# A change to a kernel

A Trainium2 kernel in raw Bass. Each change is traced through the code before it is run; then its result is given, and at the end why.

## The inputs

From the reference program:

~~~python
kernel_name = 'mk_xattn_ffn_d1_seqx_r8_2634f3'
~~~

The reference program's inputs, by name, type and shape:

~~~text
x: float32 [32, 56, 256]
ctx_2048: float32 [32, 1500, 256]
mask_BxS2_bf1: bool [32, 1500]
L0_xattn_Wq: float32 [256, 256]
L0_xattn_Wk: float32 [256, 64]
L0_xattn_Wv: float32 [256, 64]
L0_xattn_Wo: float32 [256, 256]
L0_ffn_gate_w: float32 [256, 32]
L0_ffn_wg: float32 [32, 256, 96]
L0_ffn_wu: float32 [32, 256, 96]
L0_ffn_wd: float32 [32, 96, 256]
L0_ffn_sg: float32 [256, 192]
L0_ffn_su: float32 [256, 192]
L0_ffn_sd: float32 [192, 256]
~~~

## The kernel

This version passes the check below. Parts that the changes do not touch are left out, as marked.

~~~python
from contextlib import ExitStack
import numpy as np
import concourse.bass as bass
from concourse import mybir
F32 = mybir.dt.float32
BF16 = mybir.dt.bfloat16
U8 = mybir.dt.uint8
F32R = mybir.dt.float32r
ALU = mybir.AluOpType
ACT = mybir.ActivationFunctionType
AX_X = mybir.AxisListType.X
B, NQ, D = 32, 56, 256
NK = 1500
G, J, DH = 4, 4, 16
H = G * J
T = B * NQ
NT = T // 128
BLK = 448
NBLK = T // BLK
E, TOPK, FE, FS = 32, 6, 96, 192
HID = E * FE + FS
NH = -(-HID // 128)
HP = NH * 128
EPS = 1e-5
THIRD = [(0, 512), (512, 512), (1024, NK - 1024)]
CHUNK = [(c, min(128, NK - c)) for c in range(0, NK, 128)]
NC = len(CHUNK)
QH = H * NQ
TQ = 2 * NQ
NU = 3 * 2 * G
def batch_order():
    cost = {"st": 36, "pv": 41, "kv": 86, "vt": 22, "last": 41, "mx": 15, "qb": 0, "o": 0}
    work = []
    for c in range(NC):
        if c == NC - 1:
            work.append(("mx",))
        work.append(("st", c))
        if c == 0:
            work += [("last",), ("o", 0), ("vt", 2)]
        if c in (2, 3, 4):
            work.append(("o", c - 1))
        if c == 5:
            work.append(("qb",))
        if c in KV_STEPS:
            work.append(("kv", KV_STEPS.index(c), 0))
        if c:
            work.append(("pv", c - 1))
        if c in KV_STEPS:
            work.append(("kv", KV_STEPS.index(c), 1))
        if c in (4, 8):
            work.append(("vt", c // 4 - 1))
    last = sum(cost[w[0]] for w in work) - UNITS_END
    order, done, n = [], 0, 0
    for w in work:
        order.append(w)
        done += cost[w[0]]
        burst = 0
        while n < NU and burst < UNITS_BURST and done >= UNITS_BEGIN + (last - UNITS_BEGIN) * n / (NU - 1):
            order.append(("u", n))
            n += 1
            burst += 1
    assert n == NU
    return order
UNITS_BEGIN, UNITS_END, UNITS_BURST = 80, 330, 2
KV_STEPS = (2, 6, 10)
ORDER = batch_order()
NBAND = 6
BANDS = NBAND * DH
EXTRA = BANDS
MASKROW = EXTRA + 12
ROWS = MASKROW + 1
MASKED = -2.0 ** 100
VSTEPS = [1, 2, 4]
UP = list(range(16, 32)) * 2
CREDIT = 2
def _dram_in(nc, name, shape, dt):
    return nc.dram_tensor(name, shape, dt, kind="ExternalInput").ap()
def build(nc, x_nat, x_tr, ctx_tr, mask, w_q, w_kv, w_o, gate_w, w_moe, c_ident, c_identb, c_krows,
          c_qrows, c_sel, out_tr):
    ctx = ExitStack()
    with ctx:
        def sb(name, shape, dt, scope=ctx):
            return scope.enter_context(nc.sbuf_tensor(name, shape, dt))
        def sem(name):
            return ctx.enter_context(nc.semaphore(name))
        ident = sb("ident", [128, 128], F32)
        identb = sb("identb", [128, 128], BF16)
        wq = sb("wq", [128, 2, D], F32)
        wkv = sb("wkv", [128, 2, 128], F32)
        wo = sb("wo", [128, J, D], F32)
        gate = sb("gate", [128, 2, E], F32)
        resid = sb("resid", [128, 2, T], F32)
# ... lines 93 to 100 left out
        att = ExitStack()
        qst = sb("qst", [ROWS, H, T], BF16, att)
        kvin = [sb(f"kvin{p}", [128, 2, NK], F32, att) for p in range(2)]
        kst = [sb(f"kst{p}", [ROWS, G, NK], BF16, att) for p in range(2)]
        kvf = [sb(f"kvf{p}", [128, 512], F32, att) for p in range(2)]
        kparts = [sb(f"kparts{p}", [64, 3, 512], BF16, att) for p in range(2)]
# ... lines 107 to 109 left out
        qs = [sb(f"qs{p}", [ROWS, QH], BF16, att) for p in range(2)]
        qb = [sb(f"qb{p}", [ROWS, QH], BF16, att) for p in range(2)]
        zero = sb("zero", [ROWS, 1], BF16, att)
# ... lines 113 to 115 left out
        nparts = sb("nparts", [TQ, 2 * G, 3], BF16, att)
        maskin = probs[0][:, :].bitcast(U8)[0:B, 0:NK]
        maskb = probs[1][:, :].bitcast(BF16)[0:B, 0:NK]
        qparts = sb("qparts", [128, 3, T], BF16, att)
        qf = [sb(f"qf{p}", [128, BLK], F32, att) for p in range(2)]
        qres = sb("qres", [128, BLK], F32, att)
        ssum, srec = (qf[p][:, 0:224] for p in range(2))
        attn_flat = attn[:, :, :].rearrange("p j t -> p (j t)")
        xnat = attn_flat[:, 0:NT * D].rearrange("p (n d) -> p n d", d=D)
        xnT = attn_flat[:, NT * D:NT * D + 2 * T].rearrange("p (h t) -> p h t", h=2)
        att.close()
        wmoe = sb("wmoe", [128, NH, 6, 128], F32)
        assert NH * 6 * 128 * 4 <= H * T * 2 + 2 * 2 * NK * 4
        x1nat, x2T = xnat, xnT
# ... lines 130 to 146 left out
        stp = [ctx.enter_context(nc.psum_tensor(f"stp{p}", [128, 2, 512], F32)) for p in range(2)]
        sbk = [ctx.enter_context(nc.psum_tensor(f"sbk{p}", [128, 512], F32)) for p in range(2)]
        obk = ctx.enter_context(nc.psum_tensor("obk", [128, 512], F32))
        misc = ctx.enter_context(nc.psum_tensor("misc", [128, 512], F32))
        sbkb = sbk[0][:, :].bitcast(BF16)
        qbank = [stp[0][:, 0, :], stp[0][:, 1, :], stp[1][:, 0, :], stp[1][:, 1, :]]
        k_parts = nc.dram_tensor("k_parts", (2, NBAND, DH * G, NK), BF16, kind="Internal").ap()
        q_parts = nc.dram_tensor("q_parts", (2, NBAND, 128, T), BF16, kind="Internal").ap()
        mask_bias = nc.dram_tensor("mask_bias", (B, NK), BF16, kind="Internal").ap()
        x_in = sem("x_in")
        small_in = sem("small_in")
        mask_in = sem("mask_in")
        rows_in = sem("rows_in")
        mask_cut = sem("mask_cut")
        mask_out = sem("mask_out")
# ... lines 162 to 165 left out
        xn_done = sem("xn_done")
        xt_ready = sem("xt_ready")
        xt_done = sem("xt_done")
        q_ready = sem("q_ready")
        q_out = sem("q_out")
        q_cut = sem("q_cut")
        qw_done = sem("qw_done")
        qst_in = sem("qst_in")
        kvin_in = [sem("kvin_in0"), sem("kvin_in1")]
        kv_ready = sem("kv_ready")
        kv_out = sem("kv_out")
        k_cut = sem("k_cut")
        kw_done = sem("kw_done")
        kst_in = [sem(f"kst_in{t}") for t in range(3)]
        vt_ready = sem("vt_ready")
        v_done = sem("v_done")
        s_ready = sem("s_ready")
# ... lines 183 to 185 left out
        qs_done = sem("qs_done")
        qb_done = sem("qb_done")
        qmax_done = sem("qmax_done")
        st_ready = sem("st_ready")
# ... lines 190 to 203 left out
        NWP = 4
        WP = [(n * NH // NWP, (n + 1) * NH // NWP) for n in range(NWP)]
# ... lines 206 to 214 left out
        out_done = sem("out_done")
        out_sent = sem("out_sent")
        block = ctx.enter_context(nc.Block())
        def over_batches(eng, part):
            part(-2, -1, 0, now=False, nxt=False, kv=True, end=False)
            part(-1, -1, 1, now=False, nxt=True, kv=True, end=False)
            part(0, 0, 0, now=True, nxt=True, kv=True, end=False)
            part(1, 0, 1, now=True, nxt=True, kv=True, end=True)
            with eng.Fori(1, B // 2 - 1) as i:
                for p in range(2):
                    part(2 * i + p, i, p, now=True, nxt=True, kv=True, end=True)
            part(B - 2, B // 2 - 1, 0, now=True, nxt=True, kv=False, end=True)
            part(B - 1, B // 2 - 1, 1, now=True, nxt=False, kv=False, end=True)
            part(B, B // 2, 0, now=False, nxt=False, kv=False, end=True)
        def included(now, nxt, kv, end):
            has = {"st": now, "pv": now, "u": nxt, "qb": nxt, "mx": nxt, "kv": kv, "last": end, "o": end}
            return [w for w in ORDER if (nxt if w == ("vt", 2) else kv if w[0] == "vt" else has[w[0]])]
        def wait_weights(eng, k):
            for n, (a, _) in enumerate(WP):
                if k == a:
                    eng.wait_ge(w_in[n], 16)
        @block.sync
        def _(sync):
            sync.dma_start(xnat, x_nat.rearrange("(n p) d -> p n d", p=128)).then_inc(x_in, 16)
            for dst, src in [(ident[:, :], c_ident), (identb[:, :], c_identb),
                             (wq[:, :, :], w_q.rearrange("(h p) n -> p h n", p=128)),
                             (wkv[:, :, :], w_kv.rearrange("(h p) n -> p h n", p=128)),
                             (wo[:, :, :], w_o), (gate[:, :, :], gate_w.rearrange("(h p) n -> p h n", p=128)),
                             (resid[:, :, :], x_tr.rearrange("(h p) t -> p h t", p=128))]:
                sync.dma_start(dst, src).then_inc(small_in, 16)
            for p in range(2):
                sync.dma_start(kvin[p][:, :, :], ctx_tr[p].rearrange("(h p) k -> p h k", p=128)) \
                    .then_inc(kvin_in[p], 16)
            sync.dma_start(maskin, mask).then_inc(mask_in, 16)
            for p in range(2):
                sync.dma_start(kst[p][EXTRA:MASKROW, :, :], c_krows).then_inc(rows_in, 16)
            sync.dma_start(qst[EXTRA:ROWS, :, :], c_qrows).then_inc(rows_in, 16)
            sync.wait_ge(mask_cut, 1)
            sync.dma_start(mask_bias, maskb).then_inc(mask_out, 16)
            sync.wait_ge(mask_out, 16)
            for m in range(2):
                sync.wait_ge(q_cut, 4 * NBLK * (m + 1))
                for band, part, n in [(0, 0, 3), (3, 1, 2), (5, 2, 1)]:
                    sync.dma_start(q_parts[m, band:band + n].rearrange("b r t -> r b t"),
                                   qparts[:, part:part + 1, :].to_broadcast([128, n, T])).then_inc(qw_done, 16)
                sync.wait_ge(qw_done, 48 * (m + 1))
                sync.dma_start(qst[0:BANDS, m * 8:m * 8 + 8, :],
                               q_parts[m].rearrange("b (d h) t -> (b d) h t", h=8)).then_inc(qst_in, 16)
            def part(b, i, p, now, nxt, kv, end):
                if nxt and kv:
                    sync.wait_ge(kv_ready, 3 * (b + 2))
                    load_ctx(b + 3, (p + 3) % 2)
                for t in range(3 if kv else 0):
                    k0, ks = THIRD[t]
                    k = 3 * (b + 2) + t
                    sync.wait_ge(k_cut, 3 * k + 3)
                    for band, m in [(0, 3), (3, 2), (5, 1)]:
                        if now and m == 1:
                            sync.wait_ge(st_ready, NC * b + 4 * t + 4)
                        sync.dma_start(k_parts[p, band:band + m, :, k0:k0 + ks].rearrange("b r k -> r b k"),
                                       kparts[(p + t) % 2][:, 0:m, 0:ks]).then_inc(kw_done, 16)
                    sync.wait_ge(kw_done, 48 * (k + 1))
                    sync.dma_start(kst[p][0:BANDS, :, k0:k0 + ks],
                                   k_parts[p, :, :, k0:k0 + ks].rearrange("b (d g) k -> (b d) g k", g=G)) \
                        .then_inc(kst_in[t], 16)
                    sync.dma_start(kst[p][MASKROW:ROWS, :, k0:k0 + ks],
                                   row(mask_bias, b + 2)[:, k0:k0 + ks].unsqueeze(1).to_broadcast([1, G, ks])) \
                        .then_inc(kst_in[t], 16)
            def row(a, r):
                return a[bass.ds(r, 1), :]
            def load_ctx(r, n):
                src = ctx_tr[bass.ds(r, 1)].rearrange("o (h p) k -> p (o h) k", p=128)
                sync.dma_start(kvin[n][:, :, :], src).then_inc(kvin_in[n], 16)
            over_batches(sync, part)
            sync.wait_ge(qs_done, B)
            sync.wait_ge(kv_ready, 3 * B)
            sync.wait_ge(kvin_in[0], 16 * (B // 2 + 1))
# ... lines 292 to 302 left out
        def _(pe):
            def turn(src, n, banks, ready, before, base):
                pe.wait_ge(before, base + 2 * n + 2)
                if n >= 2:
                    pe.wait_ge(xt_done, base // 2 + n - 1)
                for a in range(2):
                    for h in range(2):
                        mm = pe.transpose(banks[n % 2][:, h * 256 + a * 128:h * 256 + a * 128 + 128],
                                          src[:, 2 * n + a, h * 128:h * 128 + 128], ident[:, :])
                mm.then_inc(ready, 1)
            pe.wait_ge(small_in, 16 * 7)
            for n in range(NT // 2):
                turn(xnat, n, sbk, xt_ready, xn_done, 0)
            pe.wait_ge(xt_done, NT // 2)
            for m in range(2):
                for t in range(NBLK):
                    if m:
                        pe.wait_ge(q_out, NBLK * (m - 1) + t + 1)
                    for h in range(2):
                        mm = pe.matmul(qbank[t][:, 0:BLK], wq[:, h, m * 128:m * 128 + 128],
                                       xnT[:, h, bass.ds(t * BLK, BLK)], start=(h == 0), stop=(h == 1))
                    mm.then_inc(q_ready, 1)
            def scores(b, p, c):
                k0, ks = CHUNK[c]
                if c == 0:
                    pe.wait_ge(qmax_done, b + 1)
                pe.wait_ge(exp_done, NC * b + c - 1 + CREDIT)
                for g in range(G):
                    mm = pe.matmul(stp[c % 2][0:ks, g // 2, (g % 2) * 224:(g % 2) * 224 + 224],
                                   kst[p][:, g, k0:k0 + ks], qb[p][:, g * 224:g * 224 + 224], start=True, stop=True)
                mm.then_inc(st_ready, 1)
            def values(b, p, c):
                ks = CHUNK[c][1]
                if c == 0:
                    pe.wait_ge(o_done, b + 1)
                if c % 4 == 0:
                    pe.wait_ge(v_done, 4 * b + VSTEPS[c // 4])
                pe.wait_ge(exp_done, NC * b + c + 1 + CREDIT)
                for g in range(G):
                    mm = pe.matmul(obk[32 * g:32 * g + 32, 0:224], vaug[p][0:ks, c, g, :],
                                   probs[c % 2][0:ks, g * 224:g * 224 + 224], start=(c == 0), stop=(c == NC - 1))
                if c == NC - 1:
                    mm.then_inc(pv_ready, 1)
            def unit(b, n, u):
                t, q = divmod(u, 2 * G)
                k0, ks = THIRD[t]
                if q == 0:
                    pe.wait_ge(kst_in[t], 32 * (b + 1))
                if u == 0:
                    pe.wait_ge(qs_done, b + 1)
                if u >= 2 or not isinstance(b, int) or b > 0:
                    pe.wait_ge(max_done, NU * b + u - 1)
                pe.matmul(sbk[u % 2][0:TQ, 0:ks], qs[n][:, q * TQ:q * TQ + TQ],
                          kst[n][:, q // 2, k0:k0 + ks], start=True, stop=True).then_inc(s_ready, 1)
            def project(b, i, p, t, h):
                k0, ks = THIRD[t]
                if h == 0:
                    if not isinstance(b, int) or b or t:
                        pe.wait_ge(v_done, 4 * b + (VSTEPS[t - 1] if t else 0))
                    if t == 0:
                        pe.wait_ge(kvin_in[p], 16 * (i + 1))
                mm = pe.matmul(misc[:, 0:ks], wkv[:, h, :], kvin[p][:, h, k0:k0 + ks], start=(h == 0), stop=(h == 1))
                if h == 1:
                    mm.then_inc(kv_ready, 1)
            def turn_v(b, p, t):
                pe.wait_ge(kv_out, 2 * (3 * b + t) + 2)
                for a in range(4):
                    ks = CHUNK[4 * t + a][1]
                    mm = pe.transpose(misc[0:ks, a * 128:a * 128 + 128],
                                      kvf[(p + t) % 2][:, a * 128:a * 128 + ks], ident[:, :])
                mm.then_inc(vt_ready, 1)
            def turn_max(b):
                pe.wait_ge(nmax_step, 5 * (b + 1))
                for q in range(2 * G):
                    mm = pe.transpose(sbkb[EXTRA:EXTRA + 3, q * TQ:q * TQ + TQ], nparts[:, q, :],
                                      identb[0:TQ, 0:TQ])
                mm.then_inc(nmaxT_ready, 1)
            def part(b, i, p, now, nxt, kv, end):
                for w in included(now, nxt, kv, end):
                    if w[0] == "st":
                        scores(b, p, w[1])
                    elif w[0] == "pv":
                        values(b, p, w[1])
                    elif w[0] == "u":
                        unit(b + 1, (p + 1) % 2, w[1])
                    elif w[0] == "kv":
                        project(b + 2, i + 1, p, w[1], w[2])
                    elif w[0] == "vt" and w[1] == 2:
                        turn_v(b + 1, (p + 1) % 2, 2)
                    elif w[0] == "vt":
                        turn_v(b + 2, p, w[1])
                    elif w[0] == "mx":
                        turn_max(b + 1)
                    elif w[0] == "last":
                        values(b - 1, (p + 1) % 2, NC - 1)
            pe.wait_ge(q_out, 2 * NBLK)
            pe.wait_ge(rows_in, 48)
            over_batches(pe, part)
            for t in range(NBLK):
# ... lines 402 to 437 left out
            PARTS = [(0, 0), (0, 1), (1, 0)]
# ... lines 439 to 470 left out
        def _(act):
            act.wait_ge(ones_set, 1)
            for n in range(CREDIT):
                nc.scalar.activation(warm[:, n:n + 1], warm[:, n:n + 1], ACT.Exp).then_inc(exp_done, 1)
            act.wait_ge(var_done, 1)
            nc.scalar.activation(std[:, :], var[:, :], ACT.Sqrt).then_inc(std_done, 1)
            for n in range(NT // 2):
                act.wait_ge(xt_ready, n + 1)
                nc.scalar.copy(xnT[:, :, n * 256:n * 256 + 256],
                               sbk[n % 2][:, :].rearrange("p (h t) -> p h t", h=2)).then_inc(xt_done, 1)
            for k in range(2 * NBLK):
                act.wait_ge(q_ready, k + 1)
                if k >= 2:
                    act.wait_ge(q_cut, 4 * (k - 1))
                nc.scalar.mul(qf[k % 2][:, :], qbank[k % NBLK][:, 0:BLK], DH ** -0.5).then_inc(q_out, 1)
            def take_v(b, p, t):
                act.wait_ge(vt_ready, 3 * b + t + 1)
                for a, z, ks in ([(0, 4, 128)] if t < 2 else [(0, 3, 128), (3, 4, CHUNK[-1][1])]):
                    nc.scalar.copy(vaug[p][0:ks, 4 * t + a:4 * t + z, :, 0:DH],
                                          misc[0:ks, :].rearrange("k (c w g d) -> k c w g d", w=2, g=G, d=DH)
                                          [:, a:z, 1]).then_inc(v_done, 1)
            def part(b, i, p, now, nxt, kv, end):
                for w in included(now, nxt, kv, end):
                    if w[0] == "st":
                        c = w[1]
                        ks = CHUNK[c][1]
                        act.wait_ge(st_ready, NC * b + c + 1)
                        nc.scalar.activation(probs[c % 2][0:ks, :].rearrange("k (a n) -> k a n", a=2),
                                             stp[c % 2][0:ks, :, 0:448], ACT.Exp).then_inc(exp_done, 1)
                    elif w[0] == "vt" and w[1] == 2:
                        take_v(b + 1, (p + 1) % 2, 2)
                    elif w[0] == "vt":
                        take_v(b + 2, p, w[1])
                    elif w[0] == "kv" and w[2] == 1:
                        t = w[1]
                        k = 3 * (b + 2) + t
                        n = (p + t) % 2
                        ts = THIRD[t][1]
                        act.wait_ge(kv_ready, k + 1)
                        if not isinstance(k, int) or k >= 2:
                            act.wait_ge(vt_ready, k - 1)
                            act.wait_ge(k_cut, 3 * (k - 1))
                            act.wait_ge(kw_done, 48 * (k - 1))
                        nc.scalar.copy(kparts[n][:, 0, 0:ts], misc[0:64, 0:ts]).then_inc(kv_out, 1)
                        nc.scalar.copy(kvf[n][:, 0:ts], misc[:, 0:ts]).then_inc(kv_out, 1)
            act.wait_ge(ones_set, 4)
            over_batches(act, part)
            for n in range(NT // 2):
                act.wait_ge(x1t_ready, n + 1)
                nc.scalar.copy(x1nat[:, 2 * n:2 * n + 2, :],
                               sbk[n % 2][:, :].rearrange("p (a d) -> p a d", a=2)).then_inc(x1_done, 1)
            act.wait_ge(var_done, 2)
            nc.scalar.activation(std[:, :], var[:, :], ACT.Sqrt).then_inc(std_done, 1)
            for n in range(NT // 2):
                act.wait_ge(xt_ready, NT // 2 + n + 1)
                nc.scalar.copy(x2p[0][:, :, n * 256:n * 256 + 256],
                               sbk[n % 2][:, :].rearrange("p (h t) -> p h t", h=2)).then_inc(x2_high, 1)
                nc.scalar.copy(x2T[:, :, n * 256:n * 256 + 256],
                               sbk[n % 2][:, :].rearrange("p (h t) -> p h t", h=2)).then_inc(xt_done, 1)
# ... lines 530 to 532 left out
            def cut_gu(k):
                nc.scalar.copy(wgup[k % 2][0][:, :, :], wmoe[:, k, 0:4, :]).then_inc(gu_cut[0], 1)
            def cut_d(k):
                nc.scalar.copy(wdp[k % 2][0][:, :, :], wmoe[:, k, 4:6, :]).then_inc(d_cut[0], 1)
# ... lines 537 to 549 left out
            with act.Fori(1, NBLK) as t:
                tiles(t, False)
            act.wait_ge(down_done, NH * NBLK - 2)
            cut_d(NH - 1)
        @block.gpsimd
        def _(pool):
            nc.gpsimd.memset(warm[:, :], 0.0).then_inc(ones_set, 1)
            nc.gpsimd.memset(zero[:, :], 0.0).then_inc(ones_set, 1)
            for n in range(2):
                nc.gpsimd.memset(vaug[n][:, :, :, DH:32], 1.0).then_inc(ones_set, 1)
            def part(b, i, p, now, nxt, kv, end):
                for t in range(3 if kv else 0):
                    k = 3 * (b + 2) + t
                    n = (p + t) % 2
                    ts = THIRD[t][1]
                    pool.wait_ge(kv_out, 2 * k + 2)
                    if not (isinstance(k, int) and k == 0):
                        pool.wait_ge(k_cut, 3 * k)
                    nc.gpsimd.tensor_tensor(kres[:, 0:ts], kvf[n][0:64, 0:ts], kparts[n][:, 0, 0:ts],
                                            ALU.subtract).then_inc(k_cut, 1)
                    nc.gpsimd.tensor_tensor(kparts[n][:, 1, 0:ts], kvf[n][0:64, 0:ts], kparts[n][:, 0, 0:ts],
                                            ALU.subtract).then_inc(k_cut, 1)
                    pool.wait_ge(k_cut, 3 * k + 2)
                    nc.gpsimd.tensor_tensor(kparts[n][:, 2, 0:ts], kres[:, 0:ts], kparts[n][:, 1, 0:ts],
                                            ALU.subtract).then_inc(k_cut, 1)
                    if t != 1:
                        continue
                    if now:
                        pool.wait_ge(st_ready, NC * b + 1)
                        pool.wait_ge(qb_done, b + 1)
                    pool.wait_ge(ones_set, 4)
                    pool.wait_ge(rows_in, 48)
                    pool.wait_ge(qst_in, 32)
                    q = qst[:, :, bass.ds((b + 2) * NQ, NQ)]
                    nc.gpsimd.tensor_tensor(qs[p][:, :].rearrange("r (h q) -> r h q", h=H), q,
                                            zero[:, :].unsqueeze(2).to_broadcast([ROWS, H, NQ]), ALU.add) \
                        .then_inc(qs_done, 1)
            over_batches(pool, part)
            for n in range(NT // 2):
                pool.wait_ge(xt_done, NT // 2 + n + 1)
                c = slice(n * 256, n * 256 + 256)
                nc.gpsimd.tensor_tensor(x2p[1][:, :, c], x2T[:, :, c], x2p[0][:, :, c], ALU.subtract) \
                    .then_inc(x2_cut, 1)
            def cut_gu(s, k):
                pool.wait_ge(gu_cut[0], s + 1)
                nc.gpsimd.tensor_tensor(wgup[k % 2][1][:, :, :], wmoe[:, k, 0:4, :], wgup[k % 2][0][:, :, :],
                                        ALU.subtract).then_inc(gu_cut[1], 1)
            def cut_d(s, k):
                pool.wait_ge(d_cut[0], s + 1)
                nc.gpsimd.tensor_tensor(wdp[k % 2][1][:, :, :], wmoe[:, k, 4:6, :], wdp[k % 2][0][:, :, :],
                                        ALU.subtract).then_inc(d_cut[1], 1)
# ... lines 601 to 616 left out
        def _(dve):
            step = [0]
            def own(ins):
                ins.then_inc(vec, 1)
                step[0] += 1
                return step[0]
# ... lines 623 to 625 left out
            def layer_norm(x, turn):
                for n in range(NT):
                    last = own(nc.vector.bn_stats(stats[:, n, :], x[:, n, :]))
                dve.wait_ge(vec, last)
                for n in range(NT):
                    last = own(nc.vector.bn_aggr(mv[:, n, :], stats[:, n, :]))
                dve.wait_ge(vec, last)
                nc.vector.tensor_scalar(var[:, :], mv[:, :, 1], EPS, None, ALU.add).then_inc(var_done, 1)
                dve.wait_ge(std_done, turn)
                dve.wait_ge(vec, own(nc.vector.reciprocal(rstd[:, :], std[:, :])))
                dve.wait_ge(vec, own(nc.vector.tensor_tensor(newt[:, :], rstd[:, :], rstd[:, :], ALU.mult)))
                dve.wait_ge(vec, own(nc.vector.tensor_tensor(newt[:, :], newt[:, :], var[:, :], ALU.mult)))
                dve.wait_ge(vec, own(nc.vector.tensor_scalar(newt[:, :], newt[:, :], -0.5, 1.5, ALU.mult, ALU.add)))
                dve.wait_ge(vec, own(nc.vector.tensor_tensor(rstd[:, :], rstd[:, :], newt[:, :], ALU.mult)))
                for n in range(NT):
                    nc.vector.tensor_scalar(x[:, n, :], x[:, n, :], mv[:, n, 0:1], rstd[:, n:n + 1],
                                            ALU.subtract, ALU.mult).then_inc(xn_done, 1)
            dve.wait_ge(x_in, 16)
            layer_norm(xnat, 1)
            for k in range(2 * NBLK):
                m, t = divmod(k, NBLK)
                c = slice(t * BLK, t * BLK + BLK)
                dve.wait_ge(q_out, k + 1)
                if m and t == 0:
                    dve.wait_ge(qw_done, 48)
                nc.vector.tensor_copy(qparts[:, 0, c], qf[k % 2][:, :]).then_inc(q_cut, 1)
                dve.wait_ge(q_cut, 4 * k + 1)
                nc.vector.tensor_tensor(qres[:, :], qf[k % 2][:, :], qparts[:, 0, c], ALU.subtract).then_inc(q_cut, 1)
                dve.wait_ge(q_cut, 4 * k + 2)
                nc.vector.tensor_copy(qparts[:, 1, c], qres[:, :]).then_inc(q_cut, 1)
                dve.wait_ge(q_cut, 4 * k + 3)
                nc.vector.tensor_tensor(qparts[:, 2, c], qres[:, :], qparts[:, 1, c], ALU.subtract).then_inc(q_cut, 1)
                dve.wait_ge(q_cut, 4 * k + 4)
            nc.vector.memset(nmax[:, :], 0.0).then_inc(o_done, 1)
            dve.wait_ge(o_done, 1)
            def minus_max(b, p):
                dve.wait_ge(max_done, NU * (b + 1))
                nc.vector.tensor_reduce(nmax[:, :], maxp[:, :, :], AX_X, ALU.max, negate=True) \
                    .then_inc(nmax_step, 1)
                dve.wait_ge(nmax_step, 5 * b + 1)
                nc.vector.tensor_copy(nparts[:, :, 0], nmax[:, :]).then_inc(nmax_step, 1)
                dve.wait_ge(nmax_step, 5 * b + 2)
                nc.vector.tensor_tensor(nres[:, :], nmax[:, :], nparts[:, :, 0], ALU.subtract) \
                    .then_inc(nmax_step, 1)
                dve.wait_ge(nmax_step, 5 * b + 3)
                nc.vector.tensor_copy(nparts[:, :, 1], nres[:, :]).then_inc(nmax_step, 1)
                dve.wait_ge(nmax_step, 5 * b + 4)
                nc.vector.tensor_tensor(nparts[:, :, 2], nres[:, :], nparts[:, :, 1], ALU.subtract) \
                    .then_inc(nmax_step, 1)
                dve.wait_ge(nmaxT_ready, b + 1)
                dve.wait_ge(qb_done, b + 1)
                nc.vector.tensor_copy(qb[p][EXTRA:EXTRA + 3, :], sbkb[EXTRA:EXTRA + 3, 0:QH]) \
                    .then_inc(qmax_done, 1)
            def finish(b, n):
                if n == 0:
                    dve.wait_ge(pv_ready, b + 1)
                    nc.vector.tensor_copy(attn[:, :, bass.ds(b * NQ, NQ)],
                                          obk[:, 0:224].rearrange("p (j q) -> p j q", j=J)).then_inc(norm_step, 1)
                    nc.vector.stream_shuffle(ssum, obk[:, 0:224], UP).then_inc(o_done, 1)
                elif n < 3:
                    if n == 1:
                        dve.wait_ge(o_done, b + 2)
                    c = slice((n - 1) * 112, n * 112)
                    nc.vector.reciprocal(srec[:, c], ssum[:, c]).then_inc(norm_step, 1)
                else:
                    o = attn[:, :, bass.ds(b * NQ, NQ)]
                    dve.wait_ge(norm_step, 4 * b + 3)
                    nc.vector.tensor_tensor(o, o, srec.rearrange("p (j q) -> p j q", j=J), ALU.mult) \
                        .then_inc(norm_step, 1)
            def part(b, i, p, now, nxt, kv, end):
                bn = b + 1
                for w in included(now, nxt, kv, end):
                    if w[0] == "u":
                        t, q = divmod(w[1], 2 * G)
                        dve.wait_ge(s_ready, NU * bn + w[1] + 1)
                        nc.vector.tensor_reduce(maxp[:, q, t:t + 1], sbk[w[1] % 2][0:TQ, 0:THIRD[t][1]], AX_X,
                                                ALU.max).then_inc(max_done, 1)
                    elif w[0] == "qb":
                        dve.wait_ge(qs_done, bn + 1)
                        if now:
                            dve.wait_ge(st_ready, NC * b + 1)
                        nc.vector.tensor_copy(qb[(p + 1) % 2][:, :], qs[(p + 1) % 2][:, :]).then_inc(qb_done, 1)
                    elif w[0] == "mx":
                        minus_max(bn, (p + 1) % 2)
                    elif w[0] == "o":
                        finish(b - 1, w[1])
            over_batches(dve, part)
            for t in range(NBLK):
                dve.wait_ge(y_ready, t + 1)
                r = resid[:, :, bass.ds(t * BLK, BLK)]
                nc.vector.tensor_tensor(r, r, stp[t % 2][:, :, 0:BLK], ALU.add).then_inc(res_done, 1)
            dve.wait_ge(x1_done, NT // 2)
            layer_norm(x1nat, 2)
# ... lines 719 to 808 left out
def kernel(x, ctx_2048, mask_BxS2_bf1, L0_xattn_Wq, L0_xattn_Wk, L0_xattn_Wv, L0_xattn_Wo, L0_ffn_gate_w,
# ... lines 810 to 812 left out
    def f(a):
        return np.asarray(a)
    def wide(routed, shared):
        a = np.concatenate([f(routed).transpose(1, 0, 2).reshape(D, E * FE), f(shared)], 1)
        return np.pad(a, ((0, 0), (0, HP - HID)))
    x2 = f(x).reshape(T, D)
    wq = f(L0_xattn_Wq).reshape(D, 2, 8, DH).transpose(0, 1, 3, 2).reshape(D, D)
    wk = f(L0_xattn_Wk).reshape(D, G, DH).transpose(0, 2, 1).reshape(D, G * DH)
    wo = np.pad(f(L0_xattn_Wo).reshape(G, J, DH, D).transpose(0, 2, 1, 3), ((0, 0), (0, DH), (0, 0), (0, 0)))
# ... lines 822 to 839 left out
    out = nc.dram_tensor("out_tr", (D, T), F32, kind="ExternalOutput").ap()
# ... lines 841 to 844 left out
~~~

## The check

Each version is built for the chip and then run in the instruction-level simulator with its race detector on. The run must end, and the outputs must be finite and agree with the reference within bounds. A version can fail by a data race, a semaphore race, a deadlock, NaN or inf, wrong values, a read of memory that it has not written, or a refusal by the build. The simulator fills memory that was never written with NaN and refuses most reads of bytes that still belong to an earlier tile.

## Change 1, to the kernel above

~~~diff
--- before.py
+++ after.py
@@ -64,7 +64,8 @@
 UNITS_BEGIN, UNITS_END, UNITS_BURST = 80, 330, 2
 KV_STEPS = (2, 6, 10)
 ORDER = batch_order()
-NBAND = 6
+QBANDS = [0, 0, 0, 1, 1, 2]
+NBAND = len(QBANDS)
 BANDS = NBAND * DH
 EXTRA = BANDS
 MASKROW = EXTRA + 12
@@ -116,13 +117,15 @@
         nparts = sb("nparts", [TQ, 2 * G, 3], BF16, att)
         maskin = probs[0][:, :].bitcast(U8)[0:B, 0:NK]
         maskb = probs[1][:, :].bitcast(BF16)[0:B, 0:NK]
-        qparts = sb("qparts", [128, 3, T], BF16, att)
         qf = [sb(f"qf{p}", [128, BLK], F32, att) for p in range(2)]
         qres = sb("qres", [128, BLK], F32, att)
         ssum, srec = (qf[p][:, 0:224] for p in range(2))
         attn_flat = attn[:, :, :].rearrange("p j t -> p (j t)")
         xnat = attn_flat[:, 0:NT * D].rearrange("p (n d) -> p n d", d=D)
         xnT = attn_flat[:, NT * D:NT * D + 2 * T].rearrange("p (h t) -> p h t", h=2)
+        qparts0 = sb("qparts0", [128, 3, T], BF16, att)
+        qparts = [qparts0[:, :, :],
+                  attn_flat[:, 0:3 * T // 2].bitcast(BF16).rearrange("p (n t) -> p n t", n=3)]
         att.close()
         wmoe = sb("wmoe", [128, NH, 6, 128], F32)
         assert NH * 6 * 128 * 4 <= H * T * 2 + 2 * 2 * NK * 4
@@ -150,11 +153,14 @@
         misc = ctx.enter_context(nc.psum_tensor("misc", [128, 512], F32))
         sbkb = sbk[0][:, :].bitcast(BF16)
         qbank = [stp[0][:, 0, :], stp[0][:, 1, :], stp[1][:, 0, :], stp[1][:, 1, :]]
-        k_parts = nc.dram_tensor("k_parts", (2, NBAND, DH * G, NK), BF16, kind="Internal").ap()
-        q_parts = nc.dram_tensor("q_parts", (2, NBAND, 128, T), BF16, kind="Internal").ap()
+        k_parts = nc.dram_tensor("k_parts", (2, 3, DH * G, NK), BF16, kind="Internal").ap()
+        q_parts = nc.dram_tensor("q_parts", (2, 128, 3, T), BF16, kind="Internal").ap()
         mask_bias = nc.dram_tensor("mask_bias", (B, NK), BF16, kind="Internal").ap()
         x_in = sem("x_in")
+        wkv_in = sem("wkv_in")
+        wq_in = sem("wq_in")
         small_in = sem("small_in")
+        resid_in = sem("resid_in")
         mask_in = sem("mask_in")
         rows_in = sem("rows_in")
         mask_cut = sem("mask_cut")
@@ -176,7 +182,7 @@
         kv_out = sem("kv_out")
         k_cut = sem("k_cut")
         kw_done = sem("kw_done")
-        kst_in = [sem(f"kst_in{t}") for t in range(3)]
+        kst_in = [[sem(f"kst_in{p}{t}") for t in range(3)] for p in range(2)]
         vt_ready = sem("vt_ready")
         v_done = sem("v_done")
         s_ready = sem("s_ready")
@@ -215,76 +221,82 @@
         out_done = sem("out_done")
         out_sent = sem("out_sent")
         block = ctx.enter_context(nc.Block())
+        def first_batch(part):
+            part(-2, -1, 0, kv=True)
         def over_batches(eng, part):
-            part(-2, -1, 0, now=False, nxt=False, kv=True, end=False)
-            part(-1, -1, 1, now=False, nxt=True, kv=True, end=False)
-            part(0, 0, 0, now=True, nxt=True, kv=True, end=False)
-            part(1, 0, 1, now=True, nxt=True, kv=True, end=True)
+            part(-1, -1, 1, kv=True, turn=True)
+            part(-1, -1, 1, nxt=True)
+            part(0, 0, 0, now=True, nxt=True, turn=True, kv=True)
+            part(1, 0, 1, now=True, nxt=True, turn=True, kv=True, end=True)
             with eng.Fori(1, B // 2 - 1) as i:
                 for p in range(2):
-                    part(2 * i + p, i, p, now=True, nxt=True, kv=True, end=True)
-            part(B - 2, B // 2 - 1, 0, now=True, nxt=True, kv=False, end=True)
-            part(B - 1, B // 2 - 1, 1, now=True, nxt=False, kv=False, end=True)
-            part(B, B // 2, 0, now=False, nxt=False, kv=False, end=True)
-        def included(now, nxt, kv, end):
+                    part(2 * i + p, i, p, now=True, nxt=True, turn=True, kv=True, end=True)
+            part(B - 2, B // 2 - 1, 0, now=True, nxt=True, turn=True, end=True)
+            part(B - 1, B // 2 - 1, 1, now=True, end=True)
+            part(B, B // 2, 0, end=True)
+        def included(now, nxt, turn, kv, end):
             has = {"st": now, "pv": now, "u": nxt, "qb": nxt, "mx": nxt, "kv": kv, "last": end, "o": end}
-            return [w for w in ORDER if (nxt if w == ("vt", 2) else kv if w[0] == "vt" else has[w[0]])]
+            return [w for w in ORDER if (turn if w == ("vt", 2) else kv if w[0] == "vt" else has[w[0]])]
         def wait_weights(eng, k):
             for n, (a, _) in enumerate(WP):
                 if k == a:
                     eng.wait_ge(w_in[n], 16)
         @block.sync
         def _(sync):
-            sync.dma_start(xnat, x_nat.rearrange("(n p) d -> p n d", p=128)).then_inc(x_in, 16)
-            for dst, src in [(ident[:, :], c_ident), (identb[:, :], c_identb),
-                             (wq[:, :, :], w_q.rearrange("(h p) n -> p h n", p=128)),
-                             (wkv[:, :, :], w_kv.rearrange("(h p) n -> p h n", p=128)),
-                             (wo[:, :, :], w_o), (gate[:, :, :], gate_w.rearrange("(h p) n -> p h n", p=128)),
-                             (resid[:, :, :], x_tr.rearrange("(h p) t -> p h t", p=128))]:
-                sync.dma_start(dst, src).then_inc(small_in, 16)
-            for p in range(2):
+            def load_kvin(p):
                 sync.dma_start(kvin[p][:, :, :], ctx_tr[p].rearrange("(h p) k -> p h k", p=128)) \
                     .then_inc(kvin_in[p], 16)
             sync.dma_start(maskin, mask).then_inc(mask_in, 16)
+            sync.dma_start(xnat, x_nat.rearrange("(n p) d -> p n d", p=128)).then_inc(x_in, 16)
+            sync.dma_start(ident[:, :], c_ident).then_inc(wkv_in, 16)
+            sync.dma_start(wkv[:, :, :], w_kv.rearrange("(h p) n -> p h n", p=128)).then_inc(wkv_in, 16)
+            load_kvin(0)
+            sync.dma_start(wq[:, :, :], w_q.rearrange("(h p) n -> p h n", p=128)).then_inc(wq_in, 16)
             for p in range(2):
                 sync.dma_start(kst[p][EXTRA:MASKROW, :, :], c_krows).then_inc(rows_in, 16)
+            load_kvin(1)
             sync.dma_start(qst[EXTRA:ROWS, :, :], c_qrows).then_inc(rows_in, 16)
+            for dst, src in [(identb[:, :], c_identb), (wo[:, :, :], w_o),
+                             (gate[:, :, :], gate_w.rearrange("(h p) n -> p h n", p=128))]:
+                sync.dma_start(dst, src).then_inc(small_in, 16)
             sync.wait_ge(mask_cut, 1)
             sync.dma_start(mask_bias, maskb).then_inc(mask_out, 16)
             sync.wait_ge(mask_out, 16)
-            for m in range(2):
-                sync.wait_ge(q_cut, 4 * NBLK * (m + 1))
-                for band, part, n in [(0, 0, 3), (3, 1, 2), (5, 2, 1)]:
-                    sync.dma_start(q_parts[m, band:band + n].rearrange("b r t -> r b t"),
-                                   qparts[:, part:part + 1, :].to_broadcast([128, n, T])).then_inc(qw_done, 16)
-                sync.wait_ge(qw_done, 48 * (m + 1))
-                sync.dma_start(qst[0:BANDS, m * 8:m * 8 + 8, :],
-                               q_parts[m].rearrange("b (d h) t -> (b d) h t", h=8)).then_inc(qst_in, 16)
-            def part(b, i, p, now, nxt, kv, end):
-                if nxt and kv:
+            def part(b, i, p, now=False, nxt=False, turn=False, kv=False, end=False):
+                if turn and kv:
                     sync.wait_ge(kv_ready, 3 * (b + 2))
                     load_ctx(b + 3, (p + 3) % 2)
                 for t in range(3 if kv else 0):
                     k0, ks = THIRD[t]
                     k = 3 * (b + 2) + t
                     sync.wait_ge(k_cut, 3 * k + 3)
+                    for a, z in [(0, 1), (1, 3)]:
+                        if now and a == 1:
+                            sync.wait_ge(st_ready, NC * b + 4 * t + 4)
+                        sync.dma_start(k_parts[p, a:z, :, k0:k0 + ks].rearrange("n r k -> r n k"),
+                                       kparts[(p + t) % 2][:, a:z, 0:ks]).then_inc(kw_done, 16)
+                    sync.wait_ge(kw_done, 32 * (k + 1))
                     for band, m in [(0, 3), (3, 2), (5, 1)]:
-                        if now and m == 1:
-                            sync.wait_ge(st_ready, NC * b + 4 * t + 4)
-                        sync.dma_start(k_parts[p, band:band + m, :, k0:k0 + ks].rearrange("b r k -> r b k"),
-                                       kparts[(p + t) % 2][:, 0:m, 0:ks]).then_inc(kw_done, 16)
-                    sync.wait_ge(kw_done, 48 * (k + 1))
-                    sync.dma_start(kst[p][0:BANDS, :, k0:k0 + ks],
-                                   k_parts[p, :, :, k0:k0 + ks].rearrange("b (d g) k -> (b d) g k", g=G)) \
-                        .then_inc(kst_in[t], 16)
+                        sync.dma_start(kst[p][band * DH:(band + m) * DH, :, k0:k0 + ks],
+                                       k_parts[p, 0:m, :, k0:k0 + ks].rearrange("n (d g) k -> (n d) g k", g=G)) \
+                            .then_inc(kst_in[p][t], 16)
                     sync.dma_start(kst[p][MASKROW:ROWS, :, k0:k0 + ks],
                                    row(mask_bias, b + 2)[:, k0:k0 + ks].unsqueeze(1).to_broadcast([1, G, ks])) \
-                        .then_inc(kst_in[t], 16)
+                        .then_inc(kst_in[p][t], 16)
             def row(a, r):
                 return a[bass.ds(r, 1), :]
             def load_ctx(r, n):
                 src = ctx_tr[bass.ds(r, 1)].rearrange("o (h p) k -> p (o h) k", p=128)
                 sync.dma_start(kvin[n][:, :, :], src).then_inc(kvin_in[n], 16)
+            first_batch(part)
+            for m in range(2):
+                sync.wait_ge(q_cut, 3 * NBLK * (m + 1))
+                sync.dma_start(q_parts[m], qparts[m]).then_inc(qw_done, 16)
+                sync.wait_ge(qw_done, 16 * (m + 1))
+                for band, n in enumerate(QBANDS):
+                    sync.dma_start(qst[band * DH:band * DH + DH, m * 8:m * 8 + 8, :],
+                                   q_parts[m, :, n].rearrange("(d h) t -> d h t", h=8)).then_inc(qst_in, 16)
+            sync.dma_start(resid[:, :, :], x_tr.rearrange("(h p) t -> p h t", p=128)).then_inc(resid_in, 16)
             over_batches(sync, part)
             sync.wait_ge(qs_done, B)
             sync.wait_ge(kv_ready, 3 * B)
@@ -310,18 +322,6 @@
                         mm = pe.transpose(banks[n % 2][:, h * 256 + a * 128:h * 256 + a * 128 + 128],
                                           src[:, 2 * n + a, h * 128:h * 128 + 128], ident[:, :])
                 mm.then_inc(ready, 1)
-            pe.wait_ge(small_in, 16 * 7)
-            for n in range(NT // 2):
-                turn(xnat, n, sbk, xt_ready, xn_done, 0)
-            pe.wait_ge(xt_done, NT // 2)
-            for m in range(2):
-                for t in range(NBLK):
-                    if m:
-                        pe.wait_ge(q_out, NBLK * (m - 1) + t + 1)
-                    for h in range(2):
-                        mm = pe.matmul(qbank[t][:, 0:BLK], wq[:, h, m * 128:m * 128 + 128],
-                                       xnT[:, h, bass.ds(t * BLK, BLK)], start=(h == 0), stop=(h == 1))
-                    mm.then_inc(q_ready, 1)
             def scores(b, p, c):
                 k0, ks = CHUNK[c]
                 if c == 0:
@@ -343,11 +343,11 @@
                                    probs[c % 2][0:ks, g * 224:g * 224 + 224], start=(c == 0), stop=(c == NC - 1))
                 if c == NC - 1:
                     mm.then_inc(pv_ready, 1)
-            def unit(b, n, u):
+            def unit(b, i, n, u):
                 t, q = divmod(u, 2 * G)
                 k0, ks = THIRD[t]
                 if q == 0:
-                    pe.wait_ge(kst_in[t], 32 * (b + 1))
+                    pe.wait_ge(kst_in[n][t], 64 * (i + 1))
                 if u == 0:
                     pe.wait_ge(qs_done, b + 1)
                 if u >= 2 or not isinstance(b, int) or b > 0:
@@ -377,14 +377,14 @@
                     mm = pe.transpose(sbkb[EXTRA:EXTRA + 3, q * TQ:q * TQ + TQ], nparts[:, q, :],
                                       identb[0:TQ, 0:TQ])
                 mm.then_inc(nmaxT_ready, 1)
-            def part(b, i, p, now, nxt, kv, end):
-                for w in included(now, nxt, kv, end):
+            def part(b, i, p, now=False, nxt=False, turn=False, kv=False, end=False):
+                for w in included(now, nxt, turn, kv, end):
                     if w[0] == "st":
                         scores(b, p, w[1])
                     elif w[0] == "pv":
                         values(b, p, w[1])
                     elif w[0] == "u":
-                        unit(b + 1, (p + 1) % 2, w[1])
+                        unit(b + 1, i + p, (p + 1) % 2, w[1])
                     elif w[0] == "kv":
                         project(b + 2, i + 1, p, w[1], w[2])
                     elif w[0] == "vt" and w[1] == 2:
@@ -395,7 +395,22 @@
                         turn_max(b + 1)
                     elif w[0] == "last":
                         values(b - 1, (p + 1) % 2, NC - 1)
-            pe.wait_ge(q_out, 2 * NBLK)
+            pe.wait_ge(wkv_in, 32)
+            first_batch(part)
+            for n in range(NT // 2):
+                turn(xnat, n, sbk, xt_ready, xn_done, 0)
+            pe.wait_ge(xt_done, NT // 2)
+            pe.wait_ge(wq_in, 16)
+            for m in range(2):
+                for t in range(NBLK):
+                    if m:
+                        pe.wait_ge(q_out, 2 * (NBLK * (m - 1) + t + 1))
+                    for h in range(2):
+                        mm = pe.matmul(qbank[t][:, 0:BLK], wq[:, h, m * 128:m * 128 + 128],
+                                       xnT[:, h, bass.ds(t * BLK, BLK)], start=(h == 0), stop=(h == 1))
+                    mm.then_inc(q_ready, 1)
+            pe.wait_ge(q_out, 4 * NBLK)
+            pe.wait_ge(small_in, 48)
             pe.wait_ge(rows_in, 48)
             over_batches(pe, part)
             for t in range(NBLK):
@@ -474,23 +489,14 @@
                 nc.scalar.activation(warm[:, n:n + 1], warm[:, n:n + 1], ACT.Exp).then_inc(exp_done, 1)
             act.wait_ge(var_done, 1)
             nc.scalar.activation(std[:, :], var[:, :], ACT.Sqrt).then_inc(std_done, 1)
-            for n in range(NT // 2):
-                act.wait_ge(xt_ready, n + 1)
-                nc.scalar.copy(xnT[:, :, n * 256:n * 256 + 256],
-                               sbk[n % 2][:, :].rearrange("p (h t) -> p h t", h=2)).then_inc(xt_done, 1)
-            for k in range(2 * NBLK):
-                act.wait_ge(q_ready, k + 1)
-                if k >= 2:
-                    act.wait_ge(q_cut, 4 * (k - 1))
-                nc.scalar.mul(qf[k % 2][:, :], qbank[k % NBLK][:, 0:BLK], DH ** -0.5).then_inc(q_out, 1)
             def take_v(b, p, t):
                 act.wait_ge(vt_ready, 3 * b + t + 1)
                 for a, z, ks in ([(0, 4, 128)] if t < 2 else [(0, 3, 128), (3, 4, CHUNK[-1][1])]):
                     nc.scalar.copy(vaug[p][0:ks, 4 * t + a:4 * t + z, :, 0:DH],
                                           misc[0:ks, :].rearrange("k (c w g d) -> k c w g d", w=2, g=G, d=DH)
                                           [:, a:z, 1]).then_inc(v_done, 1)
-            def part(b, i, p, now, nxt, kv, end):
-                for w in included(now, nxt, kv, end):
+            def part(b, i, p, now=False, nxt=False, turn=False, kv=False, end=False):
+                for w in included(now, nxt, turn, kv, end):
                     if w[0] == "st":
                         c = w[1]
                         ks = CHUNK[c][1]
@@ -510,10 +516,23 @@
                         if not isinstance(k, int) or k >= 2:
                             act.wait_ge(vt_ready, k - 1)
                             act.wait_ge(k_cut, 3 * (k - 1))
-                            act.wait_ge(kw_done, 48 * (k - 1))
+                            act.wait_ge(kw_done, 32 * (k - 1))
                         nc.scalar.copy(kparts[n][:, 0, 0:ts], misc[0:64, 0:ts]).then_inc(kv_out, 1)
                         nc.scalar.copy(kvf[n][:, 0:ts], misc[:, 0:ts]).then_inc(kv_out, 1)
             act.wait_ge(ones_set, 4)
+            first_batch(part)
+            for n in range(NT // 2):
+                act.wait_ge(xt_ready, n + 1)
+                nc.scalar.copy(xnT[:, :, n * 256:n * 256 + 256],
+                               sbk[n % 2][:, :].rearrange("p (h t) -> p h t", h=2)).then_inc(xt_done, 1)
+            for k in range(2 * NBLK):
+                m, t = divmod(k, NBLK)
+                act.wait_ge(q_ready, k + 1)
+                nc.scalar.mul(qparts[m][:, 0, t * BLK:t * BLK + BLK], qbank[t][:, 0:BLK], DH ** -0.5) \
+                    .then_inc(q_out, 1)
+                if k >= 2:
+                    act.wait_ge(q_cut, 3 * (k - 1))
+                nc.scalar.mul(qf[k % 2][:, :], qbank[t][:, 0:BLK], DH ** -0.5).then_inc(q_out, 1)
             over_batches(act, part)
             for n in range(NT // 2):
                 act.wait_ge(x1t_ready, n + 1)
@@ -557,7 +576,11 @@
             nc.gpsimd.memset(zero[:, :], 0.0).then_inc(ones_set, 1)
             for n in range(2):
                 nc.gpsimd.memset(vaug[n][:, :, :, DH:32], 1.0).then_inc(ones_set, 1)
-            def part(b, i, p, now, nxt, kv, end):
+            def take_q(b, p):
+                nc.gpsimd.tensor_tensor(qs[p][:, :].rearrange("r (h q) -> r h q", h=H), qst[:, :, bass.ds(b * NQ, NQ)],
+                                        zero[:, :].unsqueeze(2).to_broadcast([ROWS, H, NQ]), ALU.add) \
+                    .then_inc(qs_done, 1)
+            def part(b, i, p, now=False, nxt=False, turn=False, kv=False, end=False):
                 for t in range(3 if kv else 0):
                     k = 3 * (b + 2) + t
                     n = (p + t) % 2
@@ -572,18 +595,17 @@
                     pool.wait_ge(k_cut, 3 * k + 2)
                     nc.gpsimd.tensor_tensor(kparts[n][:, 2, 0:ts], kres[:, 0:ts], kparts[n][:, 1, 0:ts],
                                             ALU.subtract).then_inc(k_cut, 1)
-                    if t != 1:
-                        continue
-                    if now:
+                    if now and t == 1:
                         pool.wait_ge(st_ready, NC * b + 1)
                         pool.wait_ge(qb_done, b + 1)
+                        take_q(b + 2, p)
+                if nxt and not now:
                     pool.wait_ge(ones_set, 4)
                     pool.wait_ge(rows_in, 48)
-                    pool.wait_ge(qst_in, 32)
-                    q = qst[:, :, bass.ds((b + 2) * NQ, NQ)]
-                    nc.gpsimd.tensor_tensor(qs[p][:, :].rearrange("r (h q) -> r h q", h=H), q,
-                                            zero[:, :].unsqueeze(2).to_broadcast([ROWS, H, NQ]), ALU.add) \
-                        .then_inc(qs_done, 1)
+                    pool.wait_ge(qst_in, 16 * 2 * NBAND)
+                    take_q(0, 0)
+                    take_q(1, 1)
+            first_batch(part)
             over_batches(pool, part)
             for n in range(NT // 2):
                 pool.wait_ge(xt_done, NT // 2 + n + 1)
@@ -644,18 +666,14 @@
             layer_norm(xnat, 1)
             for k in range(2 * NBLK):
                 m, t = divmod(k, NBLK)
-                c = slice(t * BLK, t * BLK + BLK)
-                dve.wait_ge(q_out, k + 1)
-                if m and t == 0:
-                    dve.wait_ge(qw_done, 48)
-                nc.vector.tensor_copy(qparts[:, 0, c], qf[k % 2][:, :]).then_inc(q_cut, 1)
-                dve.wait_ge(q_cut, 4 * k + 1)
-                nc.vector.tensor_tensor(qres[:, :], qf[k % 2][:, :], qparts[:, 0, c], ALU.subtract).then_inc(q_cut, 1)
-                dve.wait_ge(q_cut, 4 * k + 2)
-                nc.vector.tensor_copy(qparts[:, 1, c], qres[:, :]).then_inc(q_cut, 1)
-                dve.wait_ge(q_cut, 4 * k + 3)
-                nc.vector.tensor_tensor(qparts[:, 2, c], qres[:, :], qparts[:, 1, c], ALU.subtract).then_inc(q_cut, 1)
-                dve.wait_ge(q_cut, 4 * k + 4)
+                q = qparts[m][:, :, t * BLK:t * BLK + BLK]
+                dve.wait_ge(q_out, 2 * (k + 1))
+                nc.vector.tensor_tensor(qres[:, :], qf[k % 2][:, :], q[:, 0], ALU.subtract).then_inc(q_cut, 1)
+                dve.wait_ge(q_cut, 3 * k + 1)
+                nc.vector.tensor_copy(q[:, 1], qres[:, :]).then_inc(q_cut, 1)
+                dve.wait_ge(q_cut, 3 * k + 2)
+                nc.vector.tensor_tensor(q[:, 2], qres[:, :], q[:, 1], ALU.subtract).then_inc(q_cut, 1)
+                dve.wait_ge(q_cut, 3 * k + 3)
             nc.vector.memset(nmax[:, :], 0.0).then_inc(o_done, 1)
             dve.wait_ge(o_done, 1)
             def minus_max(b, p):
@@ -692,9 +710,9 @@
                     dve.wait_ge(norm_step, 4 * b + 3)
                     nc.vector.tensor_tensor(o, o, srec.rearrange("p (j q) -> p j q", j=J), ALU.mult) \
                         .then_inc(norm_step, 1)
-            def part(b, i, p, now, nxt, kv, end):
+            def part(b, i, p, now=False, nxt=False, turn=False, kv=False, end=False):
                 bn = b + 1
-                for w in included(now, nxt, kv, end):
+                for w in included(now, nxt, turn, kv, end):
                     if w[0] == "u":
                         t, q = divmod(w[1], 2 * G)
                         dve.wait_ge(s_ready, NU * bn + w[1] + 1)
@@ -710,6 +728,7 @@
                     elif w[0] == "o":
                         finish(b - 1, w[1])
             over_batches(dve, part)
+            dve.wait_ge(resid_in, 16)
             for t in range(NBLK):
                 dve.wait_ge(y_ready, t + 1)
                 r = resid[:, :, bass.ds(t * BLK, BLK)]
~~~

### Trace

1. The hunks in order.
- Constants: `QBANDS`, with `NBAND` = 6 as before.
- `qparts` becomes `qparts0` plus an alias over `attn_flat[:, 0:2688]`.
- `k_parts` becomes (2,3,64,NK) and `q_parts` (2,128,3,T). New semaphores are `wkv_in`, `wq_in`, `resid_in`, and `kst_in[p][t]`.
- Driver: `first_batch`, a `turn` flag, and part(-1) split in two.
- Sync: reordered loads, new part writes and band loads, q transfers after `first_batch`, resid last.
- PE: q projection after `first_batch`; `unit` gains `i`.
- ACT: q writes `qparts` part 0 directly; `kw_done` scale 32.
- Pool: `take_q` split out. DVE: three cuts per block; a `resid_in` wait.

2. Does the alias destroy live data? `xnat` is floats 0..3583 of `attn_flat` and `xnT` 3584..7167. The alias covers 0..2687, which is 5376 bf16 = 3×1792. It lies inside `xnat` only. ACT first writes it at k=4, after `q_ready` 5. PE issues that matmul after `pe.wait_ge(xt_done, NT // 2)`, so every transpose of `xnat` has been consumed. DVE's normalization writes come earlier, through `xn_done`. Closed by the `xt_done` wait.

3. Can `finish(0)` overwrite the alias while it is still being sent? Sync waits `qw_done` 32 before issuing the m=1 `qst` loads; pool waits `qst_in` 192 before `take_q(0, 0)`; scores and values of batch 0 follow. The write to `attn` follows `pv_ready`. PE's `xnT` reads are earlier in its own queue and observed by ACT through `q_ready`. Ordered.

4. q arithmetic and counts. ACT gives two `q_out` per k, and DVE waits 2(k+1): 2, 4, ..., 16. DVE gives three `q_cut` per k, and sync waits 12 and 24. At k=2 ACT waits `q_cut` 3, so block 0 has finished with `qf[0]`; at k=7 it waits 18, so block 5 has finished. PE reuses bank t for m=1 after `q_out` 2(t+1), which covers both ACT reads of that bank. `qres` is rewritten only after the wait 3k+3. Part 0 is the bf16 of the same scaled PSUM value as `qf`, so the three parts still sum to q. With two buffers the removed `qw_done` wait guards nothing.

5. Band layout. Earlier q bands were part 0 three times, part 1 twice, part 2 once; `QBANDS` is the same. Each `q_parts[m, :, n]` is [128,T], split to d=16, h=8, matching `qst[16 rows, 8, T]`. Twelve DMAs give 192, the pool's count. For k, bands 0..2 take parts 0..2, bands 3..4 parts 0..1, band 5 part 0, as before. In "(n d)" the d step is 4·NK and 16 of them make 64·NK, the n step, so the merge is regular.

6. Does `kst_in` count right? Three band loads and one mask load give 64 per batch and parity. In part(-1,-1,1) the unit is batch 0, index i+p = 0, n=0: wait 64. Part(0,0,0): batch 1, index 0, n=1: wait 64. Part(2i+1,i,1): batch 2i+2, index i+1, n=0. Last, part(30,15,0): batch 31, index 15, wait 1024. Could batch b+2's increments meet an older wait? Those loads follow `st_ready`, `NC * b + 4 * t + 4`, after batch b's units on PE. No.

7. `kst` and `k_parts` reuse. The `st_ready` wait runs at `a == 1`, before all the `kst` loads. The a=0 write to `k_parts[p]` precedes it: could it hit batch b's load? It waits `k_cut` 3k+3, reached through pool, ACT and `kv_ready` from `project(b+2)`, which PE issues after the units of batch b, each third having waited `kst_in`. Closed. `kw_done` is 32 per k, fully drained by sync each time; ACT's wait 32(k-1) names k-2's transfers, the last users of that `kparts` buffer.

8. Startup, looking for a cycle. Sync issues loads, waits for the mask (the DVE cut lies in left-out lines), then runs batch 0. PE waits `wkv_in` 32 (ident and wkv) and `kvin_in[0]` 16. ACT passes Sqrt and `ones_set` 4, then k=0,1,2; k=2 needs `vt_ready` 1, `k_cut` 3, `kw_done` 32, all obtainable from PE, pool and sync. PE then transposes with DVE's `xn_done`; DVE needed only `std_done`, which ACT gave earlier. The q loop needs `q_cut` from DVE alone. No cycle.

9. The split part(-1). With turn and kv, PE turns (0,2) after `kv_out` 6 and then projects batch 1 after `v_done` 4, and ACT's list is in the same order. k=3,4,5 need `vt_ready` 2,3,4; the fourth comes from `("vt", 0)` of batch 1 before the k=5 step. Sync loads context 2 after `kv_ready` 3. The nxt half then runs units, `qb` and `mx`. `turn` is set wherever `nxt` formerly was, so every `("vt", 2)` occurs once. DVE has no work in `first_batch`.

10. Pool queries. `nxt and not now` holds only in part(-1, nxt): `take_q` 0 and 1 after `qst_in` 192, `rows_in` 48 and `ones_set` 4. The now parts with kv are b=0..29, giving 32 `qs_done`, which equals `B`. At b=0, `take_q(2,0)` waits `st_ready` 1 and `qb_done` 1, so units of batch 0 and DVE's copy have left `qs[0]`. Sync already issued the q loads, so pool cannot starve.

11. Split loads. `wq` is covered by `wq_in`, `identb`, `wo` and `gate` by `small_in` 48 before `over_batches`, and `resid` by `dve.wait_ge(resid_in, 16)` before the add. A left-out waiter on the old `small_in` total cannot be excluded; none is printed. Inside `part` the flag named `turn` hides PE's function `turn`, but `part` never calls it, and the transposes call it outside.

12. Memory and operands. `qparts0` keeps the size of the old tensor and only moves behind `qres`; the `wmoe` cover stays 79872 ≤ 81344 bytes. Other overlays in left-out lines start after attention as far as the printed code shows. ACT writing bf16 to SBUF from PSUM is legal, pool touches SBUF only, and the DMAs touch no PSUM.

13. Nothing open remains in the printed lines. The riskiest new access is ACT's write of `qparts[1]` over `xnat`, closed by PE's `xt_done` wait before the first projection; next is the early `k_parts` write, closed by PE order behind `kst_in`. The forecast is a pass, with residual risk in unseen waits.

Verdict before the run: it passes the check (chance of passing: 87 in 100).

### Result

The version passed the check.

## Why change 1 passed

A near version failed with a semaphore race:

~~~text
SemaphoreRace: SP (I-113) increments semaphore 127:kst_in0 from 64 to 80 and is not ordered after PE (I-493)'s wait for it >= 64, which can be met by SP (I-74) (incremented it to 64) and also by this update: on hardware the wait may pass after either.
~~~

From that version to this one (the hunks that bear on the fault; one other is left out):

~~~diff
--- before.py
+++ after.py
@@ -183,5 +183,5 @@
         k_cut = sem("k_cut")
         kw_done = sem("kw_done")
-        kst_in = [sem(f"kst_in{t}") for t in range(3)]
+        kst_in = [[sem(f"kst_in{p}{t}") for t in range(3)] for p in range(2)]
         vt_ready = sem("vt_ready")
         v_done = sem("v_done")
@@ -271,16 +271,17 @@
                     k = 3 * (b + 2) + t
                     sync.wait_ge(k_cut, 3 * k + 3)
-                    if now:
-                        sync.wait_ge(st_ready, NC * b + 4 * t + 4)
-                    sync.dma_start(k_parts[p, :, :, k0:k0 + ks].rearrange("n r k -> r n k"),
-                                   kparts[(p + t) % 2][:, :, 0:ks]).then_inc(kw_done, 16)
-                    sync.wait_ge(kw_done, 16 * (k + 1))
+                    for a, z in [(0, 1), (1, 3)]:
+                        if now and a == 1:
+                            sync.wait_ge(st_ready, NC * b + 4 * t + 4)
+                        sync.dma_start(k_parts[p, a:z, :, k0:k0 + ks].rearrange("n r k -> r n k"),
+                                       kparts[(p + t) % 2][:, a:z, 0:ks]).then_inc(kw_done, 16)
+                    sync.wait_ge(kw_done, 32 * (k + 1))
                     for band, m in [(0, 3), (3, 2), (5, 1)]:
                         sync.dma_start(kst[p][band * DH:(band + m) * DH, :, k0:k0 + ks],
                                        k_parts[p, 0:m, :, k0:k0 + ks].rearrange("n (d g) k -> (n d) g k", g=G)) \
-                            .then_inc(kst_in[t], 16)
+                            .then_inc(kst_in[p][t], 16)
                     sync.dma_start(kst[p][MASKROW:ROWS, :, k0:k0 + ks],
                                    row(mask_bias, b + 2)[:, k0:k0 + ks].unsqueeze(1).to_broadcast([1, G, ks])) \
-                        .then_inc(kst_in[t], 16)
+                        .then_inc(kst_in[p][t], 16)
             def row(a, r):
                 return a[bass.ds(r, 1), :]
@@ -343,9 +344,9 @@
                 if c == NC - 1:
                     mm.then_inc(pv_ready, 1)
-            def unit(b, n, u):
+            def unit(b, i, n, u):
                 t, q = divmod(u, 2 * G)
                 k0, ks = THIRD[t]
                 if q == 0:
-                    pe.wait_ge(kst_in[t], 64 * (b + 1))
+                    pe.wait_ge(kst_in[n][t], 64 * (i + 1))
                 if u == 0:
                     pe.wait_ge(qs_done, b + 1)
@@ -384,5 +385,5 @@
                         values(b, p, w[1])
                     elif w[0] == "u":
-                        unit(b + 1, (p + 1) % 2, w[1])
+                        unit(b + 1, i + p, (p + 1) % 2, w[1])
                     elif w[0] == "kv":
                         project(b + 2, i + 1, p, w[1], w[2])
~~~

The easiest place to break was `kst_in`. The change splits part(-1): `part(-1, -1, 1, kv=True, turn=True)` now precedes `part(-1, -1, 1, nxt=True)`. PE therefore projects all of batch 1, and SP can issue batch 1's `kst` loads, before PE reaches batch 0's units.

The near version had one `kst_in[t]` for both batches. Its message fits that: SP I-74 brings `kst_in0` to 64, likely the end of batch 0's four loads. I-113 raises it to 80, likely batch 1's first load. PE I-493 waits for 64, and either update may meet it. The rule comes from the message, and the Trainium skill's DMA page gives the chip's reason: transfers in flight on one semaphore can fill each other's counts.

`kst_in = [[sem(f"kst_in{p}{t}") ...` with `pe.wait_ge(kst_in[n][t], 64 * (i + 1))` keeps batch 1 off batch 0's semaphore. Batch 2 shares it, but its `kst` loads follow `k_cut` 21, 24 and 27, reached through projections that PE issues after batch 0's units.

In the kernel before the change, part(-1) held units and projections together. Unit 0 follows `("vt", 2)`, where the cost sum is 99 against `UNITS_BEGIN` 80, and precedes the first `("kv", 0, 0)`, so PE's wait preceded batch 1's increments of `kst_in0`.

The trace in hindsight. The forecast was right. Step 6 decided it, by counting 64 per batch and parity up to 1024 and asking whether batch b+2 can meet an older wait. It did not say that the split of part(-1), seen in step 9, is what makes a shared `kst_in[t]` race; step 13 ranked the `qparts[1]` alias and the early `k_parts` write higher. Recounted: 2688 alias floats, `q_cut` 24, `qst_in` 192, 32 `qs_done`, 79872 against 81344 bytes. Step 8 (mask cut), step 11 (other `small_in` waiters) and step 12 (other overlays) touched left-out lines; the pass settles them for the simulator only.

To carry over. When a prologue is split so that a later batch's loads can be issued before the earlier batch's consumer waits, check whether both batches increment the same DMA semaphore, and which line orders the later increment after the earlier wait or after the increments that this wait counts.
